# A change to a kernel

A Trainium2 kernel in Tile for eight cores. Each change is traced through the code before it is run; then its result is given, and at the end why.

## The inputs

From the reference program:

~~~python
kernel_name = 'mk_decoder_preln_d1_seqx_r4_4fdc66'
~~~

The reference program's inputs, by name, type and shape, before any split over the cores:

~~~text
x: bfloat16 [16, 256, 256]
ctx_1024: bfloat16 [16, 77, 256]
L0_attn_W: bfloat16 [256, 768]
L0_xattn_Wq: bfloat16 [256, 256]
L0_xattn_bq: bfloat16 [256]
L0_xattn_Wk: bfloat16 [256, 256]
L0_xattn_bk: bfloat16 [256]
L0_xattn_Wv: bfloat16 [256, 256]
L0_xattn_bv: bfloat16 [256]
L0_ffn_Wfc_s: bfloat16 [256, 1024]
L0_ffn_bfc_s: bfloat16 [1024]
L0_ffn_Wproj_s: bfloat16 [1024, 256]
L0_ffn_bproj_s: bfloat16 [256]
L0_ffn_Wr: bfloat16 [256, 8]
L0_ffn_Wfc: bfloat16 [8, 256, 1024]
L0_ffn_bfc: bfloat16 [8, 1024]
L0_ffn_Wproj: bfloat16 [8, 1024, 256]
L0_ffn_bproj: bfloat16 [8, 256]
~~~

## The kernel

This version passes the check below.

~~~python
import concourse.bass as bass
import concourse.tile as tile
from concourse import mybir
from concourse.libnrt import PhysicalAddress, get_dma_mask_from_physical
from concourse.masks import make_identity
from concourse.replica_groups import logical_to_physical_core_id
F32 = mybir.dt.float32
BF = mybir.dt.bfloat16
U32 = mybir.dt.uint32
I32 = mybir.dt.int32
ACT = mybir.ActivationFunctionType
ALU = mybir.AluOpType
AX = mybir.AxisListType
ET = mybir.EngineType
P = 128
NE = 8
NH = 8
def input_shard_spec():
    core = ("core_a", "core_b", "hbm")
    return {"x": (core, None, None), "ctx_1024": (core, None, None)}
ALT = {k: True for k in ("norm10", "norm11", "norm20", "norm21", "norm30", "norm31", "kT0", "kT1", "x10", "x11", "x20", "x21",
                          "evac100", "evac101", "evac110", "evac111", "evac200", "evac201", "evac210", "evac211",
                          "evac300", "evac301", "evac310", "evac311")}
ORDER = []
FILL = 24.0
CAP = 128
class Plan:
    @staticmethod
    def hop(a, b):
        if a == b:
            return 0.0 if a == "pe" else 0.13
        return 0.19 if "pe" in (a, b) else 0.145
    def __init__(self, bank_pools):
        self.steps, self.avail, self.banks = [], {}, bank_pools
        self.filler = None
    def ready(self, key, t):
        self.avail[key] = t
    def psum(self, name, shape, dt=F32, banks=None):
        return {"name": name, "shape": shape, "dt": dt, "banks": banks}
    def step(self, eng, cost, fn, r=(), w=(), pr=0.0):
        pr = ORDER[len(self.steps)] if len(self.steps) < len(ORDER) else pr
        self.steps.append({"e": eng, "c": cost, "fn": fn, "r": r, "w": w, "pr": pr})
    def emit(self):
        key = lambda k: ("psum", k["name"]) if isinstance(k, dict) else k
        last_w, readers, nbanks = {}, {}, len(self.banks)
        tiles, users = {}, {}
        for i, s in enumerate(self.steps):
            deps = set()
            s["t0"] = 0.0
            for k in s["r"]:
                k = key(k)
                assert k in last_w or k in self.avail, k
                deps.add(last_w.get(k))
                s["t0"] = max(s["t0"], self.avail.get(k, 0.0))
            for k in s["w"]:
                k = key(k)
                deps.add(last_w.get(k))
                deps.update(readers.get(k, ()))
            for k in s["r"]:
                readers.setdefault(key(k), []).append(i)
            for k in s["w"]:
                last_w[key(k)], readers[key(k)] = i, []
            s["deps"] = deps - {None, i}
            s["ps"] = [k for k in (*s["r"], *s["w"]) if isinstance(k, dict)]
            for k in s["ps"]:
                tiles[k["name"]] = k
                users.setdefault(k["name"], set()).add(i)
        tail = [0.0] * len(self.steps)
        for i in reversed(range(len(self.steps))):
            s = self.steps[i]
            tail[i] += s["c"]
            for d in s["deps"]:
                tail[d] = max(tail[d], tail[i] + self.hop(self.steps[d]["e"], s["e"]))
        end, start, free = {}, {}, {}
        bank_of, bank_free, left = {}, [0.0] * nbanks, {n: set(u) for n, u in users.items()}
        todo = set(range(len(self.steps)))
        while todo:
            cand = []
            for i in todo:
                s = self.steps[i]
                if not all(d in end for d in s["deps"]):
                    continue
                t = max(s["t0"], free.get(s["e"], 0.0))
                for d in s["deps"]:
                    t = max(t, end[d] + self.hop(self.steps[d]["e"], s["e"]))
                ok = True
                for k in s["ps"]:
                    if k["name"] not in bank_of:
                        av = [bank_free[b] for b in (k["banks"] or range(nbanks)) if bank_free[b] is not None]
                        ok = ok and bool(av)
                        t = max(t, min(av, default=0.0))
                if ok:
                    cand.append((t, i))
            assert cand, (bank_of, bank_free, [(self.steps[i]["e"], self.steps[i]["w"], self.steps[i]["ps"]) for i in todo if all(d in end for d in self.steps[i]["deps"])])
            t0, i0 = min(cand)
            e0 = self.steps[i0]["e"]
            t, i = min(((t, i) for t, i in cand if self.steps[i]["e"] == e0 and t <= t0 + 0.12),
                       key=lambda c: (self.steps[c[1]]["pr"], -tail[c[1]], c[1]))
            s = self.steps[i]
            for k in s["ps"]:
                if k["name"] not in bank_of:
                    b = min((b for b in (k["banks"] or range(nbanks)) if bank_free[b] is not None and bank_free[b] <= t),
                            key=lambda b: -bank_free[b])
                    bank_of[k["name"]], bank_free[b] = b, None
            start[i], end[i] = t, t + s["c"]
            free[s["e"]] = end[i]
            todo.remove(i)
            for k in s["ps"]:
                left[k["name"]].discard(i)
                if not left[k["name"]]:
                    left[k["name"]] = {-1}
                    bank_free[bank_of[k["name"]]] = max(end[u] for u in users[k["name"]]) + 0.19
        made = {}
        order = [(start[i], i, None) for i in start]
        if self.filler:
            pe = sorted((start[i], end[i]) for i in start if self.steps[i]["e"] == "pe")
            for (_, t), (u, _) in zip(pe, pe[1:]):
                if u - t > 0.2 and u < self.filler[1]:
                    order.append((t + 1e-6, -1, int((u - t) * 0.8 / 0.056)))
        for _, i, n in sorted(order, key=lambda o: o[0]):
            if i < 0:
                self.filler[0](n)
                continue
            s = self.steps[i]
            for k in s["ps"]:
                if k["name"] not in made:
                    made[k["name"]] = k["t"] = self.banks[bank_of[k["name"]]].tile(k["shape"], k["dt"], tag="b", name=k["name"])
            s["fn"]()
        return start, end
def kernel(tc, ins, outs):
    nc = tc.nc
    out = outs[0]
    with (
        tc.sbuf_pool(name="const", bufs=1) as cp,
        tc.sbuf_pool(name="work", bufs=1) as wp,
        tc.psum_pool(name="pb0", bufs=1) as pb0,
        tc.psum_pool(name="pb1", bufs=1) as pb1,
        tc.psum_pool(name="pb2", bufs=1) as pb2,
        tc.psum_pool(name="pb3", bufs=1) as pb3,
        tc.psum_pool(name="pb4", bufs=1) as pb4,
        tc.psum_pool(name="pb5", bufs=1) as pb5,
        tc.psum_pool(name="pacc", bufs=1) as pacc,
    ):
        pl = Plan([pb0, pb1, pb2, pb3, pb4, pb5])
        step, psum = pl.step, pl.psum
        mm, tr = nc.tensor.matmul, nc.tensor.transpose
        act, vec, pool = nc.scalar, nc.vector, nc.gpsimd
        def sb(name, shape, dt=F32):
            return wp.tile(shape, dt, name=name)
        x_sb = cp.tile([P, 2, 2, 256], BF, name="x_sb")
        wqkv = cp.tile([P, 2, 768], BF, name="wqkv")
        ctx = cp.tile([77, 2, 256], BF, name="ctx")
        wx = cp.tile([P, 3, 2, 256], BF, name="wx")
        nc.sync.dma_start(out=x_sb[:, 0], in_=ins["x"][0].rearrange("(p j) d -> p j d", j=2))
        nc.scalar.dma_start(out=wqkv[:], in_=ins["L0_attn_W"].rearrange("(c p) f -> p c f", p=P))
        nc.sync.dma_start(out=x_sb[:, 1], in_=ins["x"][1].rearrange("(p j) d -> p j d", j=2))
        nc.sync.dma_start(out=ctx[:], in_=ins["ctx_1024"].rearrange("b s d -> s b d"))
        for i, n in ((1, "L0_xattn_Wk"), (0, "L0_xattn_Wq"), (2, "L0_xattn_Wv")):
            nc.sync.dma_start(out=wx[:, i], in_=ins[n].rearrange("(c p) f -> p c f", p=P))
        nc.scalar.preload_act_table_set("natural_log_exp_and_others")
        zeros = cp.tile([P, 512], BF, name="zeros")
        nc.vector.memset(zeros[:], 0.0)
        eps = cp.tile([P, 1], F32, name="eps")
        nc.vector.memset(eps[:], 1e-5)
        ident = cp.tile([P, P], BF, name="ident")
        make_identity(nc, ident[:])
        ve = cp.tile([77, 2, 257], BF, name="ve")
        nc.vector.memset(ve[:, :, 256:257], 1.0)
        vv = wp.tile([P, 2, 2, 257], BF, name="vv")
        nc.vector.memset(vv[:, :, :, 256:257], 1.0)
        ones = cp.tile([P, P], BF, name="ones")
        nc.vector.memset(ones[:], 1.0)
        ones1 = ones[0:1, :]
        brow = cp.tile([76, P], BF, name="brow")
        nc.gpsimd.dma_start(out=brow[72:74, :], in_=ins["L0_xattn_bq"].rearrange("(t p) -> t p", p=P))
        nc.gpsimd.dma_start(out=brow[74:76, :], in_=ins["L0_xattn_bk"].rearrange("(t p) -> t p", p=P))
        nc.gpsimd.dma_start(out=brow[0:8, :], in_=ins["L0_ffn_bfc_s"].rearrange("(t p) -> t p", p=P))
        nc.gpsimd.dma_start(out=brow[8:72, :], in_=ins["L0_ffn_bfc"].rearrange("e (t p) -> (e t) p", p=P))
        bv = cp.tile([1, 256], BF, name="bv")
        nc.gpsimd.dma_start(out=bv[:], in_=ins["L0_xattn_bv"][None, :])
        wr = cp.tile([P, 2, NE], BF, name="wr")
        nc.gpsimd.dma_start(out=wr[:], in_=ins["L0_ffn_Wr"].rearrange("(c p) f -> p c f", p=P))
        b2 = cp.tile([NE, 256], BF, name="b2")
        nc.gpsimd.dma_start(out=b2[:], in_=ins["L0_ffn_bproj"][:, :])
        b2s = cp.tile([1, 2, 256], BF, name="b2s")
        for j in range(2):
            nc.gpsimd.dma_start(out=b2s[:, j], in_=ins["L0_ffn_bproj_s"][None, :])
        mhalf = cp.tile([P, 2], F32, name="mhalf")
        nc.gpsimd.memset(mhalf[:], -0.5)
        utri = cp.tile([P, P], BF, name="utri")
        nc.gpsimd.memset(utri[:], 1.0)
        nc.gpsimd.affine_select(out=utri[:], in_=utri[:], compare_op=ALU.is_gt, fill=0.0, base=0,
                                pattern=[[1, P]], channel_multiplier=-1)
        iob = cp.tile([P, 256], BF, name="iob")
        nc.gpsimd.iota(iob[:], pattern=[[1, 256]], base=0, channel_multiplier=0,
                       allow_small_or_imprecise_dtypes=True)
        iob1 = cp.tile([P, P], BF, name="iob1")
        nc.gpsimd.iota(iob1[:], pattern=[[1, P]], base=1, channel_multiplier=0,
                       allow_small_or_imprecise_dtypes=True)
        pos = cp.tile([P, 2], F32, name="pos")
        nc.gpsimd.iota(pos[:], pattern=[[P, 2]], base=0, channel_multiplier=1,
                       allow_small_or_imprecise_dtypes=True)
        info = cp.tile([P, 2, 2, NE, 2], BF, name="info")
        for b in range(2):
            nc.gpsimd.tensor_copy(info[:, b, :, :, 0], pos[:].unsqueeze(2).to_broadcast([P, 2, NE]))
        hts = [wp.tile([P, NH, P], BF, name=f"ht{i}") for i in range(3)]
        for i in range(3):
            nc.gpsimd.memset(hts[i][:], 0.0)
        w1 = [cp.tile([P, 2, 1024], BF, name=f"w1_{e}") for e in range(NE + 1)]
        w2 = [cp.tile([P, NH, 256], BF, name=f"w2_{e}") for e in range(NE + 1)]
        for e in range(NE + 1):
            s1 = ins["L0_ffn_Wfc_s"] if e == 0 else ins["L0_ffn_Wfc"][e - 1]
            s2 = ins["L0_ffn_Wproj_s"] if e == 0 else ins["L0_ffn_Wproj"][e - 1]
            nc.sync.dma_start(out=w1[e][:], in_=s1.rearrange("(c p) f -> p c f", p=P))
            nc.sync.dma_start(out=w2[e][:], in_=s2.rearrange("(t p) f -> p t f", p=P))
        for k, t in ((("x", 0), 2.35), (("x", 1), 4.6), ("wqkv", 3.9), ("ctx", 5.0), ("wk", 5.4), ("wq", 5.8), ("wv", 6.2),
                     ("brow", 7.2), ("bv", 10.4), ("wr", 13.6), ("b2", 15.2), ("b2s", 18.4), ("const", 9.5), ("ident", 2.9), ("expset", 2.3)):
            pl.ready(k, t)
        for e in range(NE + 1):
            pl.ready(("w1", e), 7.2 + 3.18 * e)
            pl.ready(("w2", e), 8.8 + 3.18 * e)
        xn = wp.tile([P, 2, 2, 256], BF, name="xn")
        xnT = [wp.tile([P, 2, 256], BF, name=f"xnT{b}") for b in range(2)]
        qT = [wp.tile([P, 2, 256], BF, name=f"qT{b}") for b in range(2)]
        kk = wp.tile([P, 2, 2, 256], BF, name="kk")
        kv = wp.tile([P, 2, 2, 257], BF, name="kv")
        x1 = wp.tile([P, 2, 2, 256], F32, name="x1")
        x2 = [wp.tile([P, 2, 256], F32, name=f"x2{b}") for b in range(2)]
        x2n = wp.tile([P, 2, 2, 256], BF, name="x2n")
        x2T = [wp.tile([P, 2, 256], BF, name=f"x2T{b}") for b in range(2)]
        x3n = [wp.tile([P, 2, 256], BF, name=f"x3n{b}") for b in range(2)]
        x3T = [wp.tile([P, 2, 256], BF, name=f"x3T{b}") for b in range(2)]
        yo = [wp.tile([P, 2, 256], BF, name=f"yo{b}") for b in range(2)]
        COLD, WARM = 1 / 1.9e3, 1 / 1.95e3
        def layernorm(n, b, src, skey, dst, dstT, pr, bf_src=False):
            st = sb(f"st{n}{b}", [P, 2, 6])
            mv = sb(f"mv{n}{b}", [P, 2, 2])
            rs = sb(f"rs{n}{b}", [P, 2])
            nm = sb(f"nm{n}{b}", [P, 1])
            for j in range(2):
                step("dve", 0.335, lambda j=j: vec.bn_stats(st[:, j], src[:, j]), [(*skey, j)], [("st", n, b, j)], pr)
            for j in range(2):
                step("dve", 0.075, lambda j=j: vec.bn_aggr(mv[:, j], st[:, j]), [("st", n, b, j)], [("mv", n, b, j)], pr)
            def rstd():
                act.activation(rs[:], mv[:, :, 1], ACT.Ln, bias=eps[:])
                act.activation(rs[:], rs[:], ACT.Exp, scale=-0.5)
            step("act", 0.36, rstd, [("mv", n, b, 0), ("mv", n, b, 1), "expset"], [("rs", n, b)], pr)
            step("dve", 0.23 if bf_src else 0.323,
                 lambda: vec.tensor_scalar(dst[:, 0], src[:, 0], mv[:, 0, 0:1], rs[:, 0:1], ALU.subtract, ALU.mult),
                 [("rs", n, b), ("mv", n, b, 0), (*skey, 0)], [("n", n, b, 0)], pr)
            if ALT[f"norm{n}{b}"]:
                step("dve", 0.07, lambda: vec.scalar_tensor_tensor(nm[:], mv[:, 1, 0:1], -1.0, rs[:, 1:2], ALU.mult, ALU.mult),
                     [("rs", n, b), ("mv", n, b, 1)], [("nm", n, b)], pr)
                step("act", 0.49, lambda: act.activation(dst[:, 1], src[:, 1], ACT.Identity, bias=nm[:], scale=rs[:, 1:2]),
                     [("rs", n, b), ("nm", n, b), (*skey, 1)], [("n", n, b, 1)], pr)
            else:
                step("act", 0.0, lambda: None, [("rs", n, b)], [("nm", n, b)], pr)
                step("dve", 0.23 if bf_src else 0.323,
                     lambda: vec.tensor_scalar(dst[:, 1], src[:, 1], mv[:, 1, 0:1], rs[:, 1:2], ALU.subtract, ALU.mult),
                     [("rs", n, b), ("mv", n, b, 1), (*skey, 1)], [("n", n, b, 1)], pr)
            for j in range(2):
                t = psum(f"lt{n}{b}{j}", [P, 2, P], BF)
                def tp(j=j, t=t):
                    for c in range(2):
                        tr(t["t"][:, c], dst[:, j, c * P:(c + 1) * P], ident[:])
                step("pe", 256 * COLD, tp, [("n", n, b, j), "ident"], [t], pr)
                if ALT[f"evac{n}{b}{j}"]:
                    step("act", 0.264, lambda j=j, t=t: act.copy(dstT[:, :, j * P:(j + 1) * P], t["t"][:]), [t], [("nT", n, b, j)], pr)
                else:
                    step("dve", 0.198, lambda j=j, t=t: vec.tensor_copy(dstT[:, :, j * P:(j + 1) * P], t["t"][:]), [t], [("nT", n, b, j)], pr)
        def elu1(name, n, dst, ps, view, dkey, pr):
            e = sb(f"e{name}", [P, n], BF)
            m = sb(f"m{name}", [P, n], BF)
            step("act", 0.051 + n / 1.2e3, lambda: act.activation(e[:], view(), ACT.Exp), [ps, "expset"], [("e", name)], pr)
            step("dve", 0.068 + n / 3.84e3, lambda: vec.tensor_scalar_min(m[:], e[:], 1.0), [("e", name)], [("m", name)], pr)
            step("dve", 0.068 + n / 0.96e3, lambda: vec.scalar_tensor_tensor(dst, view(), 1.0, m[:], ALU.add, ALU.max),
                 [ps, ("m", name)], [dkey], pr)
        def residual(name, op, z, zkey, src, skey, dst, dkey, pr):
            step("dve", 0.396, lambda: vec.scalar_tensor_tensor(dst[:, 0], op["t"][:, 0], z[:, 0:1], src[:, 0], ALU.mult, ALU.add),
                 [op, zkey, (*skey, 0)], [(*dkey, 0)], pr)
            if ALT[name]:
                t = sb(f"t{name}", [P, 256])
                step("act", 0.36, lambda: act.mul(t[:], op["t"][:, 1], z[:, 1:2]), [op, zkey], [("t", name)], pr)
                step("pool", 0.45, lambda: pool.tensor_add(dst[:, 1], t[:], src[:, 1]), [("t", name), (*skey, 1)], [(*dkey, 1)], pr)
            else:
                step("act", 0.0, lambda: None, [zkey], [("t", name)], pr)
                step("dve", 0.396, lambda: vec.scalar_tensor_tensor(dst[:, 1], op["t"][:, 1], z[:, 1:2], src[:, 1], ALU.mult, ALU.add),
                     [op, zkey, (*skey, 1)], [(*dkey, 1)], pr)
        def attn(b, pr):
            layernorm(1, b, x_sb[:, b], ("xs", b), xn[:, b], xnT[b], pr, True)
            qp = psum(f"qp{b}", [P, 2, 256])
            def qmm():
                for dc in range(2):
                    for Dc in range(2):
                        mm(qp["t"][:, dc], wqkv[:, Dc, dc * P:(dc + 1) * P], xnT[b][:, Dc], start=Dc == 0, stop=Dc == 1)
            for j in range(2):
                kp = psum(f"kp{b}{j}", [P, 512])
                def kmm(j=j, kp=kp):
                    for Dc in range(2):
                        mm(kp["t"][:], xnT[b][:, Dc, j * P:(j + 1) * P], wqkv[:, Dc, 256:768], start=Dc == 0, stop=Dc == 1)
                step("pe", 1024 * COLD, kmm, [("nT", 1, b, j), "wqkv"], [kp], pr)
                elu1(f"k{b}{j}", 256, kk[:, b, j], kp, lambda kp=kp: kp["t"][:, 0:256], ("kk", b, j), pr)
                step("act", 0.264, lambda j=j, kp=kp: act.copy(vv[:, b, j, 0:256], kp["t"][:, 256:512]), [kp], [("vv", b, j)], pr)
            step("pe", 1024 * COLD, qmm, [("nT", 1, b, 0), ("nT", 1, b, 1), "wqkv"], [qp], pr + 0.01)
            elu1(f"q{b}", 512, qT[b][:].rearrange("p a b -> p (a b)"), qp, lambda: qp["t"][:].rearrange("p a b -> p (a b)"), ("qT", b), pr)
            for dc in range(2):
                vp = psum(f"vp{b}{dc}", [P, 257])
                def kvmm(dc=dc, vp=vp):
                    for j in range(2):
                        mm(vp["t"][:], kk[:, b, j, dc * P:(dc + 1) * P], vv[:, b, j], start=j == 0, stop=j == 1)
                step("pe", 514 * COLD, kvmm, [("kk", b, 0), ("kk", b, 1), ("vv", b, 0), ("vv", b, 1)], [vp], pr)
                step("act", 0.265, lambda dc=dc, vp=vp: act.copy(kv[:, b, dc], vp["t"][:]), [vp], [("kv", b, dc)], pr)
            op = psum(f"op{b}", [P, 2, 256])
            dp = psum(f"dp{b}", [P, 2])
            z = sb(f"z{b}", [P, 2])
            def den():
                for j in range(2):
                    for dc in range(2):
                        mm(dp["t"][:, j:j + 1], qT[b][:, dc, j * P:(j + 1) * P], kv[:, b, dc, 256:257], start=dc == 0, stop=dc == 1)
            def rz():
                vec.tensor_scalar_add(z[:], dp["t"][:], 1e-6)
                vec.reciprocal(z[:], z[:])
            step("pe", 0.25, den, [("qT", b), ("kv", b, 0), ("kv", b, 1)], [dp], pr)
            step("dve", 0.27, rz, [dp], [("z", b)], pr)
            for j in range(2):
                def num(j=j):
                    for dc in range(2):
                        mm(op["t"][:, j], qT[b][:, dc, j * P:(j + 1) * P], kv[:, b, dc, 0:256], start=dc == 0, stop=dc == 1)
                step("pe", 512 * COLD, num, [("qT", b), ("kv", b, 0), ("kv", b, 1)], [op], pr)
            residual(f"x1{b}", op, z, ("z", b), x_sb[:, b], ("xs", b), x1[:, b], ("x1", b), pr)
        for b in range(2):
            for j in range(2):
                pl.ready(("xs", b, j), 2.4 if b == 0 else 4.7)
        ctxT = cp.tile([P, 2, 2, 77], BF, name="ctxT")
        wqT = cp.tile([P, 2, 256], BF, name="wqT")
        bcol = cp.tile([P, 76], F32, name="bcol")
        bqc = cp.tile([P, 2], BF, name="bqc")
        bk16 = cp.tile([P, 2], F32, name="bk16")
        kT = cp.tile([P, 2, 154], BF, name="kT")
        mT = cp.tile([P, 2, 154], BF, name="mT")
        crow = cp.tile([1, 154], BF, name="crow")
        def context(pr):
            for b in range(2):
                t = psum(f"ct{b}", [P, 2, 78], BF)
                def tp(b=b, t=t):
                    for c in range(2):
                        tr(t["t"][:, c, 0:77], ctx[:, b, c * P:(c + 1) * P], ident[0:77, 0:77])
                step("pe", 154 * COLD, tp, ["ctx", "ident"], [t], pr)
                step("act", 0.18, lambda b=b, t=t: act.copy(ctxT[:, :, b], t["t"][:, :, 0:77]), [t], [("ctxT", b)], pr)
            t = psum("wqt", [P, 2, 2, P], BF)
            def tq():
                for dc in range(2):
                    for Dc in range(2):
                        tr(t["t"][:, dc, Dc], wx[:, 0, Dc, dc * P:(dc + 1) * P], ident[:])
            step("pe", 512 * COLD, tq, ["wq", "ident"], [t], pr)
            step("act", 0.48, lambda: act.copy(wqT[:].rearrange("p a b -> p (a b)"), t["t"][:].rearrange("p a b c -> p (a b c)")), [t], ["wqT"], pr)
            tb = psum("bt", [P, 76], BF)
            step("pe", 76 * COLD, lambda: tr(tb["t"][:], brow[:], ident[0:76, 0:76]), ["brow", "ident"], [tb], pr)
            step("act", 0.12, lambda: act.copy(bcol[:], tb["t"][:]), [tb], ["bcol"], pr)
            step("pool", 0.13, lambda: pool.tensor_copy(bqc[:], bcol[:, 72:74]), ["bcol"], ["bqc"], pr)
            step("pool", 0.13, lambda: pool.tensor_scalar_mul(bk16[:], bcol[:, 74:76], 1.0 / 16), ["bcol"], ["bk16"], pr)
            for dc in range(2):
                kp = psum(f"ktp{dc}", [P, 154])
                def kmm(dc=dc, kp=kp):
                    for Dc in range(2):
                        mm(kp["t"][:], wx[:, 1, Dc, dc * P:(dc + 1) * P], ctxT[:, Dc].rearrange("p b s -> p (b s)"), start=Dc == 0, stop=Dc == 1)
                step("pe", 308 * COLD, kmm, ["wk", ("ctxT", 0), ("ctxT", 1)], [kp], pr)
                if ALT[f"kT{dc}"]:
                    step("act", 0.28, lambda dc=dc, kp=kp: act.activation(kT[:, dc], kp["t"][:], ACT.Identity, bias=bk16[:, dc:dc + 1], scale=1.0 / 16),
                         [kp, "bk16"], [("kT", dc)], pr)
                else:
                    step("dve", 0.285, lambda dc=dc, kp=kp: vec.tensor_scalar(kT[:, dc], kp["t"][:], bcol[:, 74 + dc:75 + dc], 1.0 / 16, ALU.add, ALU.mult),
                         [kp, "bcol"], [("kT", dc)], pr)
            mp = psum("mp", [P, 2, 154])
            def mmm():
                for Dc in range(2):
                    for dc in range(2):
                        mm(mp["t"][:, Dc], wqT[:, dc, Dc * P:(Dc + 1) * P], kT[:, dc], start=dc == 0, stop=dc == 1)
            step("pe", 616 * COLD, mmm, ["wqT", ("kT", 0), ("kT", 1)], [mp], pr)
            step("act", 0.31, lambda: act.copy(mT[:], mp["t"][:]), [mp], ["mT"], pr)
            cr = psum("cr", [1, 154])
            def crm():
                for dc in range(2):
                    mm(cr["t"][:], bqc[:, dc:dc + 1], kT[:, dc], start=dc == 0, stop=dc == 1)
            step("pe", 0.4, crm, ["bqc", ("kT", 0), ("kT", 1)], [cr], pr)
            step("act", 0.18, lambda: act.copy(crow[:], cr["t"][:]), [cr], ["crow"], pr)
            for b in range(2):
                vp = psum(f"vep{b}", [77, 256])
                def vmm(b=b, vp=vp):
                    for Dc in range(2):
                        mm(vp["t"][:], ctxT[:, Dc, b], wx[:, 2, Dc], start=Dc == 0, stop=False)
                    mm(vp["t"][:], ones1[:, 0:77], bv[:], start=False, stop=True)
                step("pe", 0.86, vmm, ["wv", "bv", ("ctxT", b)], [vp], pr + 0.02)
                step("act", 0.264, lambda b=b, vp=vp: act.copy(ve[:, b, 0:256], vp["t"][:]), [vp], [("ve", b)], pr + 0.02)
        def xattn(b, pr):
            layernorm(2, b, x1[:, b], ("x1", b), x2n[:, b], x2T[b], pr)
            sp = psum(f"sp{b}", [P, 2, 77])
            mx = sb(f"mx{b}", [P, 2])
            aa = sb(f"aa{b}", [P, 2, 77], BF)
            aT = sb(f"aT{b}", [77, 2, P], BF)
            for j in range(2):
                def smm(j=j):
                    for Dc in range(2):
                        mm(sp["t"][:, j], x2T[b][:, Dc, j * P:(j + 1) * P], mT[:, Dc, b * 77:(b + 1) * 77], start=Dc == 0, stop=False)
                    mm(sp["t"][:, j], ones1, crow[:, b * 77:(b + 1) * 77], start=False, stop=True)
                step("pe", 0.41, smm, [("nT", 2, b, j), "mT", "crow"], [sp], pr)
            step("dve", 0.225, lambda: vec.tensor_reduce(mx[:], sp["t"][:], axis=AX.X, op=ALU.max, negate=True), [sp], [("mx", b)], pr)
            for j in range(2):
                step("act", 0.208, lambda j=j: act.activation(aa[:, j], sp["t"][:, j], ACT.Exp, bias=mx[:, j:j + 1]),
                     [sp, ("mx", b), "expset"], [("aa", b, j)], pr)
            t = psum(f"at{b}", [77, 2, P], BF)
            def ta(j):
                tr(t["t"][:, j], aa[:, j], ident[:])
            for j in range(2):
                step("pe", 0.2, lambda j=j: ta(j), [("aa", b, j)], [t], pr)
            step("dve", 0.198, lambda: vec.tensor_copy(aT[:], t["t"][:]), [t], [("aT", b)], pr)
            op = psum(f"xo{b}", [P, 2, 256])
            dp = psum(f"xd{b}", [P, 2])
            z = sb(f"xz{b}", [P, 2])
            def den():
                for j in range(2):
                    mm(dp["t"][:, j:j + 1], aT[:, j], ve[:, b, 256:257], start=True, stop=True)
            def num():
                for j in range(2):
                    mm(op["t"][:, j], aT[:, j], ve[:, b, 0:256], start=True, stop=True)
            step("pe", 0.2, den, [("aT", b)], [dp], pr)
            step("pe", 512 * COLD, num, [("aT", b), ("ve", b)], [op], pr)
            step("dve", 0.075, lambda: vec.reciprocal(z[:], dp["t"][:]), [dp], [("xz", b)], pr)
            residual(f"x2{b}", op, z, ("xz", b), x1[:, b], ("x1", b), x2[b], ("x2", b), pr)
        acc = [pacc.tile([P, 2, 256], F32, name=f"acc{b}") for b in range(2)]
        pm = [wp.tile([P, 2, NE, P], BF, name=f"pm{b}") for b in range(2)]
        psh, ash, dsh, rts = {}, {}, {}, {}
        cfull = sb("cfull", [1, 2, NE])
        over = sb("over", [1, 1], I32)
        rks = {}
        cnts = [sb(f"cnt{b}", [1, NE], I32) for b in range(2)]
        gTs = [wp.tile([NE, 2, P], BF, name=f"gT{b}") for b in range(2)]
        def router(b, pr):
            layernorm(3, b, x2[b], ("x2", b), x3n[b], x3T[b], pr)
            lp = psum(f"lp{b}", [P, 2, NE])
            m8 = sb(f"m8{b}", [P, 2, NE])
            i8 = sb(f"i8{b}", [P, 2, NE], U32)
            i2 = sb(f"i2{b}", [P, 2, 2], BF)
            oh = sb(f"oh{b}", [P, 2, 2, NE], BF)
            sel = sb(f"sel{b}", [P, 2, NE], BF)
            d = sb(f"d{b}", [P, 2])
            rk1 = sb(f"rk1{b}", [P, 2, NE])
            cnt = cnts[b]
            gg = sb(f"gg{b}", [P, 2, 2])
            og = sb(f"og{b}", [P, 2, 2, NE])
            gb = sb(f"gb{b}", [P, 2, NE], BF)
            def lmm(j):
                for Dc in range(2):
                    mm(lp["t"][:, j], x3T[b][:, Dc, j * P:(j + 1) * P], wr[:, Dc], start=Dc == 0, stop=Dc == 1)
            for j in range(2):
                step("pe", 0.06, lambda j=j: lmm(j), [("nT", 3, b, j), "wr"], [lp], pr)
            for j in range(2):
                step("dve", 0.14, lambda j=j: vec.max(m8[:, j], lp["t"][:, j]), [lp], [("m8", b, j)], pr)
            for j in range(2):
                step("dve", 0.14, lambda j=j: vec.max_index(i8[:, j], m8[:, j], lp["t"][:, j]), [lp, ("m8", b, j)], [("i8", b, j)], pr)
            step("dve", 0.07, lambda: vec.tensor_copy(i2[:], i8[:, :, 0:2]), [("i8", b, 0), ("i8", b, 1)], [("i2", b)], pr)
            step("dve", 0.102, lambda: vec.tensor_tensor(oh[:], iob[:, 0:NE].unsqueeze(1).unsqueeze(1).to_broadcast([P, 2, 2, NE]),
                                                         i2[:].unsqueeze(3).to_broadcast([P, 2, 2, NE]), op=ALU.is_equal),
                 [("i2", b), "const"], [("oh", b)], pr)
            step("dve", 0.08, lambda: vec.tensor_add(sel[:], oh[:, :, 0], oh[:, :, 1]), [("oh", b)], [("sel", b)], pr)
            rk = psum(f"rk{b}", [P, 3, NE])
            def rmm():
                mm(rk["t"][:, 0], utri[:], sel[:, 0], start=True, stop=True)
                mm(rk["t"][:, 1], utri[:], sel[:, 1], start=True, stop=False)
                mm(rk["t"][:, 1], ones[:], sel[:, 0], start=False, stop=True)
                mm(rk["t"][:, 2], ones[:], sel[:, 0], start=True, stop=False)
                mm(rk["t"][:, 2], ones[:], sel[:, 1], start=False, stop=True)
            step("pe", 0.15, rmm, [("sel", b), "const"], [rk], pr)
            step("dve", 0.075, lambda: vec.tensor_scalar(cnt[:], rk["t"][0:1, 2], 1.0, 128.0, ALU.max, ALU.min), [rk], [("cnt", b)], pr)
            step("dve", 0.075, lambda: vec.tensor_copy(cfull[:, b], rk["t"][0:1, 2]), [rk], [("cfull", b)], pr + 0.4)
            rks[b] = rk1
            step("dve", 0.085, lambda: vec.scalar_tensor_tensor(rk1[:], rk["t"][:, 0:2], 1.0, sel[:], ALU.add, ALU.mult), [rk, ("sel", b)], [("rk1", b)], pr)
            for e in range(NE):
                on_dve = b == 0 and e < 3
                def pmk(e=e, on_dve=on_dve):
                    for j in range(2):
                        (vec if on_dve else pool).tensor_scalar(pm[b][:, j, e], iob1[:], rk1[:, j, e:e + 1], None, ALU.is_equal)
                step("dve" if on_dve else "pool", 0.33 if on_dve else 1.15, pmk, [("rk1", b), "const"], [("pm", b, e)], pr + 0.1 + 0.01 * e)
            step("dve", 0.07, lambda: vec.tensor_sub(d[:], m8[:, :, 0], m8[:, :, 1]), [("m8", b, 0), ("m8", b, 1)], [("d", b)], pr + 0.05)
            rts[b] = (d, oh, gg, og, gb)
        def shapes(b, pr):
            cnt = cnts[b]
            def shp(et, eng, sh):
                for h in range(2):
                    _, vals = nc.values_load_multi_w_load_instructions(
                        cnt[:, 4 * h:4 * h + 4], engines=(et,), min_val=1, max_val=128,
                        skip_runtime_bounds_check_because="clamped to 1..128 by the tensor_scalar that writes them")
                    hs = [eng.shape_register(b * NE + 4 * h + i) for i in range(4)]
                    eng.move_shape(hs, [[(1, r), (P, 2)] if eng is nc.vector else [(1, r)] for r in vals])
                    for i in range(4):
                        sh[b, 4 * h + i] = hs[i]
            for k, et, eng, sh in (("pe", ET.PE, nc.tensor, psh), ("act", ET.Activation, nc.scalar, ash), ("dve", ET.DVE, nc.vector, dsh)):
                step(k, 0.4, lambda et=et, eng=eng, sh=sh: shp(et, eng, sh), [("cnt", b), "gelu"], [("sh", k, b)], pr)
        def gates(b, gp):
            d, oh, gg, og, gb = rts[b]
            step("act", 0.1, lambda: act.activation(d[:], d[:], ACT.Tanh, scale=0.5), [("d", b), "gelu"], [("ed", b)], gp)
            step("dve", 0.07, lambda: vec.tensor_scalar(gg[:, :, 0], d[:], 0.5, 0.5, ALU.mult, ALU.add), [("ed", b)], [("g0", b)], gp)
            step("dve", 0.07, lambda: vec.tensor_scalar(gg[:, :, 1], d[:], -0.5, 0.5, ALU.mult, ALU.add), [("ed", b)], [("g1", b)], gp)
            step("dve", 0.1, lambda: vec.tensor_tensor(og[:], oh[:], gg[:].unsqueeze(3).to_broadcast([P, 2, 2, NE]), op=ALU.mult),
                 [("g0", b), ("g1", b), ("oh", b)], [("og", b)], gp)
            step("dve", 0.085, lambda: vec.tensor_add(gb[:], og[:, :, 0], og[:, :, 1]), [("og", b)], [("gbv", b)], gp)
            step("dve", 0.077, lambda: vec.tensor_copy(info[:, b, :, :, 1], gb[:]), [("gbv", b), "const"], [("gb", b)], gp)
            t = psum(f"gt{b}", [NE, 2, P], BF, (0, 1))
            def tg():
                for j in range(2):
                    tr(t["t"][:, j], gb[:, j], ident[:])
            step("pe", 0.4, tg, [("gbv", b)], [t], gp + 1)
            step("dve", 0.198, lambda: vec.tensor_copy(gTs[b][:], t["t"][:]), [t], [("gT", b)], gp + 1)
        hs = [sb(f"hs{b}", [P, NH, 256], BF) for b in range(2)]
        fw1, fw2, fh = sb("fw1", [P, 2, 1024], BF), sb("fw2", [P, NH, 256], BF), sb("fh", [P, NH, 256], BF)
        def shared(b, pr):
            step("pe", 0.4, lambda: mm(acc[b][:], ones1, b2s[:], start=True, stop=False), ["b2s", "gelu"], [("acc", b)], pr)
            for hp in range(NH // 2):
                ps = psum(f"sf{b}{hp}", [P, 2, 256], F32, FC1B)
                def f1(hp=hp, ps=ps):
                    for k in range(2):
                        ht = 2 * hp + k
                        for Dc in range(2):
                            mm(ps["t"][:, k], w1[0][:, Dc, ht * P:(ht + 1) * P], x3T[b][:, Dc], start=Dc == 0, stop=Dc == 1)
                step("pe", 1024 * WARM, f1, [("nT", 3, b, 0), ("nT", 3, b, 1), ("w1", 0)], [ps], pr)
                for k in range(2):
                    ht = 2 * hp + k
                    step("act", 0.358, lambda ht=ht, k=k, ps=ps: act.activation(hs[b][:, ht], ps["t"][:, k], ACT.Gelu_apprx_tanh, bias=bcol[:, ht:ht + 1]),
                         [ps, "bcol", "gelu"], [("hs", b, ht)], pr)
            def gb2():
                for j in range(2):
                    mm(acc[b][:, j], gTs[b][:, j], b2[:], start=False, stop=False)
            step("pe", 512 * WARM, gb2, [("gT", b), "b2"], [("acc", b)], pr + 0.05)
            for ht in range(NH):
                def f2(ht=ht):
                    for j in range(2):
                        mm(acc[b][:, j], hs[b][:, ht, j * P:(j + 1) * P], w2[0][:, ht], start=False, stop=False)
                step("pe", 512 * WARM, f2, [("hs", b, ht), ("w2", 0)], [("acc", b)], pr + 0.05)
        def overflow(pr):
            step("dve", 0.1, lambda: vec.tensor_reduce(over[:], cfull[:].rearrange("p b e -> p (b e)"), axis=AX.X, op=ALU.max),
                 [("cfull", 0), ("cfull", 1)], ["over"], pr)
            def branch():
                ov = nc.values_load(over[:], min_val=0, max_val=256,
                                    skip_runtime_bounds_check_because="a count of the 256 tokens of one batch")
                with tc.If(ov > CAP):
                    gr = sb("gr", [P, 2, 2, NE])
                    gc = sb("gc", [P, 2, 2])
                    bc = sb("bc", [P, NH])
                    for b in range(2):
                        vec.scalar_tensor_tensor(gr[:, b], rks[b][:], float(CAP), rts[b][4][:], ALU.is_gt, ALU.mult)
                    with tc.For_i(0, NE, 1) as e:
                        nc.sync.dma_start(out=fw1[:], in_=ins["L0_ffn_Wfc"][bass.ds(e, 1)].rearrange("o (c p) f -> p (o c) f", p=P))
                        nc.sync.dma_start(out=fw2[:], in_=ins["L0_ffn_Wproj"][bass.ds(e, 1)].rearrange("o (t p) f -> p (o t) f", p=P))
                        vec.tensor_copy(bc[:], bcol[:, bass.ds(e * NH + NH, NH)])
                        for b in range(2):
                            vec.tensor_copy(gc[:, b], gr[:, b, :, bass.ds(e, 1)].rearrange("p j o -> p (j o)"))
                        for b in range(2):
                            for ht in range(NH):
                                ps = pb2.tile([P, 256], F32, tag="b", name="ovf")
                                for Dc in range(2):
                                    mm(ps[:], fw1[:, Dc, ht * P:(ht + 1) * P], x3T[b][:, Dc], start=Dc == 0, stop=Dc == 1)
                                act.activation(fh[:, ht], ps[:], ACT.Gelu_apprx_tanh, bias=bc[:, ht:ht + 1])
                            for j in range(2):
                                ps = pb3.tile([P, 256], F32, tag="b", name="ovy")
                                for ht in range(NH):
                                    mm(ps[:], fh[:, ht, j * P:(j + 1) * P], fw2[:, ht], start=ht == 0, stop=ht == NH - 1)
                                vec.scalar_tensor_tensor(x2[b][:, j], ps[:], gc[:, b, j:j + 1], x2[b][:, j], ALU.mult, ALU.add)
            step("pe", 0.5, branch, ["over", ("gb", 0), ("gb", 1)] + [("hs", b, ht) for b in range(2) for ht in range(NH)], ["x2f"], pr)
        R = 4
        xss = [sb(f"xs{i}", [P, 2, P], BF) for i in range(R)]
        tgs = [sb(f"tg{i}", [P, 2]) for i in range(R)]
        gs = [sb(f"g{i}", [P, 256], BF) for i in range(R)]
        yts = [sb(f"yt{i}", [P, 2, P], BF) for i in range(R)]
        yss = [sb(f"ys{i}", [P, 256], BF) for i in range(R)]
        for i in range(R):
            pool.memset(yts[i][:], 0.0)
        def unit(b, e, pr):
            u = b * NE + e
            i = u % R
            xs, tg, g, yt, ys, hT = xss[i], tgs[i], gs[i], yts[i], yss[i], hts[u % 3]
            xg = psum(f"xg{u}", [P, 258], F32, (0,))
            def gather():
                r = psh[b, e]
                for Dc in range(2):
                    for j in range(2):
                        mm(xg["t"][:, Dc * P:(Dc + 1) * P].shape_from_register(r), x3n[b][:, j, Dc * P:(Dc + 1) * P],
                           pm[b][:, j, e].shape_from_register(r), start=j == 0, stop=j == 1)
                for j in range(2):
                    mm(xg["t"][:, 256:258], pm[b][:, j, e], info[:, b, j, e], start=j == 0, stop=j == 1)
            step("pe", 0.2, gather, [("n", 3, b, 0), ("n", 3, b, 1), ("pm", b, e), ("gb", b), ("sh", "pe", b), "gelu"], [xg], pr - 1.5)
            step("dve", 0.2, lambda: vec.tensor_copy(xs[:].shape_from_register(dsh[b, e]),
                                                     xg["t"][:, 0:256].rearrange("p (a b) -> p a b", a=2).shape_from_register(dsh[b, e])),
                 [xg, ("sh", "dve", b)], [("xsu", i)], pr - 1.5)
            step("dve", 0.07, lambda: vec.tensor_copy(tg[:], xg["t"][:, 256:258]), [xg], [("tg", i)], pr - 1)
            step("dve", 0.256, lambda: vec.tensor_scalar(g[:], iob[:], tg[:, 0:1], tg[:, 1:2], ALU.is_equal, ALU.mult), [("tg", i)], [("g", i)], pr)
            for hq in range(2):
                ps = psum(f"f{u}{hq}", [P, 4, P], F32, FC1B)
                def f1(hq=hq, ps=ps):
                    r = psh[b, e]
                    for k in range(4):
                        ht = 4 * hq + k
                        for Dc in range(2):
                            mm(ps["t"][:, k].shape_from_register(r), w1[e + 1][:, Dc, ht * P:(ht + 1) * P],
                               xs[:, Dc].shape_from_register(r), start=Dc == 0, stop=Dc == 1)
                step("pe", 0.28, f1, [("xsu", i), ("w1", e + 1), ("sh", "pe", b)], [ps], pr)
                def gl(hq=hq, ps=ps):
                    ra = ash[b, e]
                    for k in range(4):
                        ht = 4 * hq + k
                        c = (e + 1) * 8 + ht
                        act.activation(hT[:, ht].shape_from_register(ra), ps["t"][:, k].shape_from_register(ra),
                                       ACT.Gelu_apprx_tanh, bias=bcol[:, c:c + 1])
                step("act", 0.8, gl, [ps, "bcol", "gelu", ("sh", "act", b)], [("hT", u % 3, hq)], pr)
            yp = psum(f"y{u}", [P, 2, P], F32, (1, 0))
            def f2():
                r = psh[b, e]
                for dc in range(2):
                    for ht in range(NH):
                        mm(yp["t"][:, dc].shape_from_register(r), w2[e + 1][:, ht, dc * P:(dc + 1) * P],
                           hT[:, ht].shape_from_register(r), start=ht == 0, stop=ht == NH - 1)
            step("pe", 0.56, f2, [("hT", u % 3, 0), ("hT", u % 3, 1), ("w2", e + 1)], [yp], pr)
            step("dve", 0.2, lambda: vec.tensor_copy(yt[:].shape_from_register(dsh[b, e]), yp["t"][:].shape_from_register(dsh[b, e])), [yp], [("yt", i)], pr)
            yq = psum(f"q{u}", [P, 2, P], BF, (1, 0))
            def ty():
                for dc in range(2):
                    tr(yq["t"][:, dc], yt[:, dc], ident[:])
            step("pe", 256 * WARM, ty, [("yt", i)], [yq], pr)
            step("dve", 0.198, lambda: vec.tensor_copy(ys[:], yq["t"][:].rearrange("p a b -> p (a b)")), [yq], [("ys", i)], pr)
            last = e == NE - 1
            def comb():
                for j in range(2):
                    mm(acc[b][:, j], g[:, j * P:(j + 1) * P], ys[:], start=False, stop=last and j == 1)
            step("pe", 512 * WARM, comb, [("g", i), ("ys", i)], [("acc", b)], pr)
        rcv = wp.tile([P, 2, 8, 512], BF, name="rcv")
        ov = out.rearrange("(r b) (p j) d -> b r p j d", r=8, j=2)
        def send(cc, b, j0, j1):
            for arm in tc.SwitchCoreId([ET.Pool, ET.SP], n=256):
                lgc = arm.logical
                rank = lgc % 8
                me = int(arm) % 128
                if rank:
                    dst = logical_to_physical_core_id(lgc - rank, arm.node_id_4) % 128
                    pa = PhysicalAddress.from_phys(dst, node_id=arm.node_id_4)
                    cc.remote_dma(rcv[:, b, rank, j0 * 256:j1 * 256], yo[b][:, j0:j1].rearrange("p j d -> p (j d)"), remote_sem=cc.sems[b + j0], pid=pa.pnc,
                                  routing_id=pa.rid, dma_engine_mask=get_dma_mask_from_physical(me, dst))
                else:
                    if b == 0:
                        cc.wait_entry_barrier(synchronizes=[rcv[:]])
                    nc.sync.dma_start(out=ov[b, 0, :, j0:j1], in_=yo[b][:, j0:j1])
                    total = 0
                    for r in range(1, 8):
                        s = logical_to_physical_core_id(lgc + r, arm.node_id_4) % 128
                        total += bin(get_dma_mask_from_physical(s, me)).count("1")
                    cc.wait_inc(cc.sems[b + j0], total, acquire=[rcv[:, b, :, j0 * 256:j1 * 256]])
                    for j in range(j0, j1):
                        nc.sync.dma_start(out=ov[b, 1:8, :, j].rearrange("r p d -> p r d"), in_=rcv[:, b, 1:8, j * 256:j * 256 + 256])
        FC1B = (2, 3, 4, 5)
        def warmup(n):
            for _ in range(n):
                mm(acc[1][:, 0, 0:P], zeros[:, 0:P], zeros[:, 0:P], start=True, stop=True)
        step("pe", 3.4, lambda: warmup(30), [], [("acc", 1)], -1.0)
        pl.filler = (warmup, FILL)
        PB = 0.0
        PC = 0.2
        attn(0, 0.0)
        context(PC)
        xattn(0, 0.0)
        router(0, 0.0)
        attn(1, PB)
        xattn(1, PB)
        router(1, PB)
        step("act", 1.3, lambda: act.preload_act_table_set("gelu_apprx_tanh_and_others"), [], ["expset", "gelu"], 1.0)
        gates(0, 1.5)
        gates(1, 1.7)
        shapes(0, 2.5)
        shapes(1, 3.6)
        shared(0, 2.0)
        shared(1, 3.0)
        overflow(3.9)
        for b in range(2):
            for e in range(NE):
                unit(b, e, 4.0 + b * NE + e)
            for j in range(2):
                step("dve", 0.35, lambda b=b, j=j: vec.tensor_add(yo[b][:, j], acc[b][:, j], x2[b][:, j]), [("acc", b), "x2f"], [("yo", b, j)], 4.0 + b * NE + NE)
            if b == 0:
                step("pool", 0.0, lambda: send(cc, 0, 0, 2), [("yo", 0, 0), ("yo", 0, 1)], ["send"], 4.0 + NE)
            else:
                for j in range(2):
                    step("pool", 0.0, lambda j=j: send(cc, 1, j, j + 1), [("yo", 1, j)], ["send"], 4.0 + 2 * NE)
        with (
            tc.collective(replica_groups=[list(range(8))], shared_outs=[rcv[:]], sems=3) as cc,
            tc.manual_schedule(),
        ):
            pl.emit()
~~~

## The check

Each version is built for the chip and then run in the instruction-level simulator with its race detector on. The run must end, and the outputs must be finite and agree with the reference within bounds. A version can fail by a data race, a semaphore race, a deadlock, NaN or inf, wrong values, a read of memory that it has not written, or a refusal by the build. The simulator fills memory that was never written with NaN and refuses most reads of bytes that still belong to an earlier tile. Tile gives a tile its slot at its first write; tiles of one tag take their slots in the order in which the code first writes them, while other ready work may be reordered; a deadlock over slots is found when the kernel is built.

## Change 1, to the kernel above

~~~diff
--- before.py
+++ after.py
@@ -22,7 +22,7 @@
                           "evac100", "evac101", "evac110", "evac111", "evac200", "evac201", "evac210", "evac211",
                           "evac300", "evac301", "evac310", "evac311")}
 ORDER = []
-FILL = 24.0
+FILL = 31.0
 CAP = 128
 class Plan:
     @staticmethod
@@ -115,8 +115,8 @@
         if self.filler:
             pe = sorted((start[i], end[i]) for i in start if self.steps[i]["e"] == "pe")
             for (_, t), (u, _) in zip(pe, pe[1:]):
-                if u - t > 0.2 and u < self.filler[1]:
-                    order.append((t + 1e-6, -1, int((u - t) * 0.8 / 0.056)))
+                if u - t > 0.12 and u < self.filler[1]:
+                    order.append((t + 1e-6, -1, int((u - t) * 0.9 / 0.056)))
         for _, i, n in sorted(order, key=lambda o: o[0]):
             if i < 0:
                 self.filler[0](n)
@@ -495,7 +495,7 @@
                     for i in range(4):
                         sh[b, 4 * h + i] = hs[i]
             for k, et, eng, sh in (("pe", ET.PE, nc.tensor, psh), ("act", ET.Activation, nc.scalar, ash), ("dve", ET.DVE, nc.vector, dsh)):
-                step(k, 0.4, lambda et=et, eng=eng, sh=sh: shp(et, eng, sh), [("cnt", b), "gelu"], [("sh", k, b)], pr)
+                step(k, 0.9 if k == "pe" else 0.4, lambda et=et, eng=eng, sh=sh: shp(et, eng, sh), [("cnt", b), "gelu"], [("sh", k, b)], pr)
         def gates(b, gp):
             d, oh, gg, og, gb = rts[b]
             step("act", 0.1, lambda: act.activation(d[:], d[:], ACT.Tanh, scale=0.5), [("d", b), "gelu"], [("ed", b)], gp)
@@ -530,12 +530,12 @@
             def gb2():
                 for j in range(2):
                     mm(acc[b][:, j], gTs[b][:, j], b2[:], start=False, stop=False)
-            step("pe", 512 * WARM, gb2, [("gT", b), "b2"], [("acc", b)], pr + 0.05)
+            step("pe", 512 * WARM, gb2, [("gT", b), "b2"], [("acc", b)], 5.4 + 8 * b)
             for ht in range(NH):
                 def f2(ht=ht):
                     for j in range(2):
                         mm(acc[b][:, j], hs[b][:, ht, j * P:(j + 1) * P], w2[0][:, ht], start=False, stop=False)
-                step("pe", 512 * WARM, f2, [("hs", b, ht), ("w2", 0)], [("acc", b)], pr + 0.05)
+                step("pe", 512 * WARM, f2, [("hs", b, ht), ("w2", 0)], [("acc", b)], 5.5 + 8 * b + 0.3 * ht)
         def overflow(pr):
             step("dve", 0.1, lambda: vec.tensor_reduce(over[:], cfull[:].rearrange("p b e -> p (b e)"), axis=AX.X, op=ALU.max),
                  [("cfull", 0), ("cfull", 1)], ["over"], pr)
@@ -565,7 +565,7 @@
                                 for ht in range(NH):
                                     mm(ps[:], fh[:, ht, j * P:(j + 1) * P], fw2[:, ht], start=ht == 0, stop=ht == NH - 1)
                                 vec.scalar_tensor_tensor(x2[b][:, j], ps[:], gc[:, b, j:j + 1], x2[b][:, j], ALU.mult, ALU.add)
-            step("pe", 0.5, branch, ["over", ("gb", 0), ("gb", 1)] + [("hs", b, ht) for b in range(2) for ht in range(NH)], ["x2f"], pr)
+            step("pe", 0.9, branch, ["over", ("gb", 0), ("gb", 1), ("sh", "pe", 0), ("sh", "pe", 1)], ["x2f"], pr)
         R = 4
         xss = [sb(f"xs{i}", [P, 2, P], BF) for i in range(R)]
         tgs = [sb(f"tg{i}", [P, 2]) for i in range(R)]
@@ -673,10 +673,10 @@
         gates(0, 1.5)
         gates(1, 1.7)
         shapes(0, 2.5)
-        shapes(1, 3.6)
+        shapes(1, 2.6)
         shared(0, 2.0)
         shared(1, 3.0)
-        overflow(3.9)
+        overflow(3.05)
         for b in range(2):
             for e in range(NE):
                 unit(b, e, 4.0 + b * NE + e)
~~~

### Trace

1. The hunks in order.
- `FILL` goes from 24.0 to 31.0. It bounds the times at which filler matmuls on `acc[1]` may be placed.
- The filler gap threshold goes from 0.2 to 0.12 and the count factor from 0.8 to 0.9. Same target, `acc[1][:, 0, 0:P]`.
- The modelled cost of the "pe" `shapes` step becomes 0.9. The order moves, and bank choices and filler counts can move with it.
- `gb2` and `f2` of `shared` get priorities 5.4 + 8b and 5.5 + 8b + 0.3ht.
- `branch` loses its 16 `("hs", b, ht)` reads, gains the two `("sh","pe",·)` reads, and costs 0.9. It touches `pb2` and `pb3` tag "b", `fw1`, `fw2`, `fh`, `x2`.
- `shapes(1, 2.6)` and `overflow(3.05)`: earlier priorities.

2. Fillers. `warmup` issues `mm(acc[1][:, 0, 0:P], ..., start=True, stop=True)`. The Trainium skill's PSUM page states that a first matmul clears the written bits of the whole bank on its quadrants. Question: can a filler land after `mm(acc[1][:], ones1, b2s[:], start=True, stop=False)`? That would lose the bias and any partial sum. Filler entries are appended after the model has run, so no dependency protects them. Only the times do.

3. The init of `acc[1]` needs "gelu", which the table load writes after every "expset" reader, the last being `rstd` of LN3 for b=1. A hand walk of b=0 without contention: statistics at 2.4, `kmm` near 5.8, `qT` near 8.6, `x1` near 11, LN2's `rstd` near 12, `x2` near 18, LN3's `rstd` ending near 19.3. Batch 1 starts at 4.7 and shares engines carrying roughly 17 µs of work each, so its `rstd` ends around 23 to 26. The 1.3 load puts "gelu" at about 24.5 to 27.5; call it tg.

4. From tg the `acc[1]` init is itself a candidate, so a PE gap over 0.12 comes only after it has been placed. Ready PE work from tg: two inits (0.8), four `f1` of `shared(0)` (about 2.1), `shapes(0)` (0.9), then `f2` steps as `hs` arrives (0.26 each), `shapes(1)`, `f1` of `shared(1)`, `branch`. That covers some 6 µs or more, which reaches about 31. A filler after the init is possible but not established by this estimate. This stays open as a risk.

5. `gb2` and `f2` priorities. All carry `w=[("acc", b)]`, so `deps.add(last_w.get(k))` chains them in program order: init, `gb2`, `f2` 0 to 7, then the `comb` steps. The last, `e == NE - 1` with j == 1, still carries `stop`. `yo` reads ("acc", b), so it follows the last `comb`. Accumulation order is unchanged, and `hs[b]` has a declared writer for each `ht`. Closed by the key chain.

6. `branch` data operands. Inside: `x3T[b]`, `bcol`, `rks[b]`, `rts[b][4]` (`gb`), `gr`, `gc`. `gb` is ordered through ("gb", b). `cfull` is ordered through `over`, declared to come from both batches. `rk1` is written before `gates` uses the router's later results in program text, and Tile tracks the real access in any case. `x2[b]` is written under "x2f", which the `yo` adds read. `fh` is separate from `hs`, so losing the `hs` reads exposes no shared SBUF buffer. The SBUF data side closes.

7. `branch` PSUM operands. The body takes `ps = pb2.tile([P, 256], F32, tag="b", name="ovf")` and `ps = pb3.tile(..., name="ovy")`. Both pools have `bufs=1`, and the model's `Plan` hands out the same slots: `FC1B = (2, 3, 4, 5)` is the bank list of `sf{b}{hp}` and `f{u}{hq}`. The `branch` step has no PSUM dict in `r` or `w`, so `s["ps"]` is empty and the model does not wait for banks 2 and 3. Question: what kept those banks empty at the branch? For the shared tiles it was the removed list, `[("hs", b, ht) for b in range(2) for ht in range(NH)]`. Every `hs` is the output of a Gelu reading an `sf` tile, so all eight `sf` tiles were finished before the branch was emitted.

8. Now the timing of the new branch. It needs `over`, both `gb`, and both PE shape loads. After tg, batch 1 still has LN3's normalize, transposes, logits, `max`, `max_index`, `rmm` and `cnt`, about 4 to 4.5 µs; then `shapes(1)` takes 0.9. The branch becomes ready near tg + 5.5 to 6.5.

9. The state of banks 2 to 5 then. Each `sf` tile costs PE 1024/1950 = 0.525 and ACT 2 × 0.358 = 0.716. Sixteen Gelus take 5.7 µs of ACT, and ACT also has LN3's norm (0.49), two evacuations (0.53), two tanh and two shape loads (0.8). ACT finishes the shared Gelus at about tg + 8 to 9. So at about tg + 6 several Gelus remain, while PE has run ahead and filled the banks.

10. The priority rule makes this systematic. `f1` of `shared(1)` has 3.0 and the branch 3.05, so a free bank among 2 to 5 goes to an `f1` first. The branch is chosen chiefly when `f1` has no bank, that is, when banks 2, 3, 4 and 5 are all held by unread `sf` tiles. If the `f1` steps are exhausted instead, their last tiles are still waiting for ACT.

11. Emission follows `sorted(order, ...)` on start time under `tc.manual_schedule()`. The Gelus on the open tiles start later than the branch, so they come after it in ACT's stream. The `If` body contains `act.activation(fh[:, ht], ps[:], ...)`, so ACT takes part in the block, which Tile schedules as one unit. The first write of `ovf` needs pb2's only slot, whose release depends on the `sf` tile's Gelu. That Gelu sits behind the block on ACT, and the block sits behind the release. The cycle exists whether or not `ov > CAP` holds at run time, because slots are settled at build.

12. Could the open tiles be only in banks 4 and 5? Bank choice is `key=lambda b: -bank_free[b]`, the most recently freed, over all four. Four tiles in a row rotate through all of them, and bank 2 or 3 alone is enough to close the cycle. An escape needs ACT to have cleared both, which the backlog in step 9 speaks against.

13. Unit tiles `f{u}{hq}` use the same banks at priority 4.0 and above. They lose to the branch at 3.05, so they add little here.

14. Weighing. The slot cycle at `ovf`/`ovy` would be met at build, ahead of any numeric effect. The filler risk in step 4 comes second, since it appears only in simulation. The exact model times are estimated by hand, which leaves some room for a pass. The forecast is a deadlock over the `pb2`/`pb3` slot.

Verdict before the run: it deadlocks (chance of passing: 27 in 100).

### Result

The version deadlocked.

~~~text
concourse.bass_interp.DeadlockException: Deadlock detected!
Tile ovf_1123 (needed by I-1100, BassTileConditionalBlock from kernel.py::545) is waiting for a slot of tag 'b' of pool 'pb2' (bufs=1); all of that tag's slots are held by sf12_1079.
If the tiles on a line above must be live at the same time, raise bufs= for their tag or give some of them another tag.
Core 0, ins I-1227, InstActivation from kernel.py::528 deadlocked waiting for instruction I-1100, BassTileConditionalBlock from kernel.py::545 to start in instruction I-1227
Core 0, ins I-1228, InstActivation from kernel.py::528 deadlocked waiting for instruction I-1227, InstActivation from kernel.py::528 to start in instruction I-1228
Core 0, ins I-1229, InstTensorScalarPtr from kernel.py::482 deadlocked waiting for instruction I-1100, BassTileConditionalBlock from kernel.py::545 to start in instruction I-1229
Core 0, ins I-1230, InstTensorScalarPtr from kernel.py::482 deadlocked waiting for instruction I-1229, InstTensorScalarPtr from kernel.py::482 to start in instruction I-1230
Core 0, ins I-1231, InstActivation from kernel.py::528 deadlocked waiting for instruction I-1228, InstActivation from kernel.py::528 to start in instruction I-1231
Core 0, ins I-1233, InstMatmult from kernel.py::586 deadlocked waiting for instruction I-1100, BassTileConditionalBlock from kernel.py::545 to start in instruction I-1233
Core 0, ins I-1234, InstMatmult from kernel.py::586 deadlocked waiting for instruction I-1233, InstMatmult from kernel.py::586 to start in instruction I-1234
Core 0, ins I-1235, InstMatmult from kernel.py::586 deadlocked waiting for instruction I-1234, InstMatmult from kernel.py::586 to start in instruction I-1235
Core 0, ins I-1236, InstMatmult from kernel.py::58
~~~

## Trying a fix

Steps 7 to 11 found it: `ovf_1123`, needed by conditional block I-1100, waits for pb2's one slot, held by `sf12_1079`; that tile's Gelu is likely among I-1227, I-1228 and I-1231, queued behind the block. The model must reserve banks 2 and 3 for the branch.

~~~diff
--- before.py
+++ after.py
@@ -115,6 +115,7 @@
         if self.filler:
             pe = sorted((start[i], end[i]) for i in start if self.steps[i]["e"] == "pe")
+            lim = min([self.filler[1]] + [start[i] for i in start if ("acc", 1) in self.steps[i]["w"] and self.steps[i]["r"]])
             for (_, t), (u, _) in zip(pe, pe[1:]):
-                if u - t > 0.12 and u < self.filler[1]:
+                if u - t > 0.12 and u <= lim:
                     order.append((t + 1e-6, -1, int((u - t) * 0.9 / 0.056)))
         for _, i, n in sorted(order, key=lambda o: o[0]):
@@ -540,4 +541,6 @@
             step("dve", 0.1, lambda: vec.tensor_reduce(over[:], cfull[:].rearrange("p b e -> p (b e)"), axis=AX.X, op=ALU.max),
                  [("cfull", 0), ("cfull", 1)], ["over"], pr)
+            ovf = psum("ovf", [P, 256], F32, (2,))
+            ovy = psum("ovy", [P, 256], F32, (3,))
             def branch():
                 ov = nc.values_load(over[:], min_val=0, max_val=256,
@@ -557,14 +560,14 @@
                         for b in range(2):
                             for ht in range(NH):
-                                ps = pb2.tile([P, 256], F32, tag="b", name="ovf")
+                                ps = ovf["t"]
                                 for Dc in range(2):
                                     mm(ps[:], fw1[:, Dc, ht * P:(ht + 1) * P], x3T[b][:, Dc], start=Dc == 0, stop=Dc == 1)
                                 act.activation(fh[:, ht], ps[:], ACT.Gelu_apprx_tanh, bias=bc[:, ht:ht + 1])
                             for j in range(2):
-                                ps = pb3.tile([P, 256], F32, tag="b", name="ovy")
+                                ps = ovy["t"]
                                 for ht in range(NH):
                                     mm(ps[:], fh[:, ht, j * P:(j + 1) * P], fw2[:, ht], start=ht == 0, stop=ht == NH - 1)
                                 vec.scalar_tensor_tensor(x2[b][:, j], ps[:], gc[:, b, j:j + 1], x2[b][:, j], ALU.mult, ALU.add)
-            step("pe", 0.9, branch, ["over", ("gb", 0), ("gb", 1), ("sh", "pe", 0), ("sh", "pe", 1)], ["x2f"], pr)
+            step("pe", 0.9, branch, ["over", ("gb", 0), ("gb", 1), ("sh", "pe", 0), ("sh", "pe", 1)], ["x2f", ovf, ovy], pr)
         R = 4
         xss = [sb(f"xs{i}", [P, 2, P], BF) for i in range(R)]
~~~

The plan now places the branch only after every user of the earlier tiles in banks 2 and 3, shared or unit ones; no `hs` reads return. The `lim` bound closes step 4: no filler can follow the bias matmul on `acc[1]`. The two tiles reuse their pools' slots, adding no bank. Risks: the branch may move among the units, and one PSUM tile made outside the `If` now serves all loop passes, as `fh` does in SBUF. Chance of passing: 80 in 100.

The patched version passed the check.

The run confirms that the slot deadlock is gone. Neither it nor any other run tests the `lim` hunk alone, and the patched version was not run on a chip. The patch cures the fault; it gives up an early start whenever banks 2 and 3 are not both free. "The model must reserve banks 2 and 3" is too strong: one tile `[P, 2, 256]` fills one bank, and its halves could serve as `ovf` and `ovy`.

## Why change 1 failed

The deciding rule is in the message: the block needs the slot of a tile first written inside it before it can start. Apart from its read and write keys, `Plan.emit` keeps a bank's earlier users ahead of a step only if the step lists a PSUM tile, and `branch` listed none. Before change 1, the reads `("hs", b, ht)` of both batches stood in for that: they put the branch after the Gelus that read every `sf` tile.

On a chip. The build stops while the instructions are being ordered, so no program exists and nothing reaches a chip.

The trace in hindsight. The forecast was right. Steps 7 to 11 decided it: no PSUM entry on the branch step, the removed `hs` reads as the protection of the shared tiles, and later Gelus stuck behind the block. Step 12's "bank 2 or 3 alone is enough" fits the message, but its "Four tiles in a row rotate through all of them" does not follow from the rule it quotes: a bank freed between two tiles is the most recently freed one and can be taken again at once. Four tiles fill four banks only if none of these tiles frees its bank in between. Of step 10's two cases the message suggests the second, with the `f1` steps exhausted, and not the one it calls chief: the first matmul listed as waiting for the block, I-1233 at line 586, belongs to `gather` and not to an `f1` of `shared`.

Step 6 is false in "before `gates` uses the router's later results in program text, and Tile tracks the real access in any case" as a closing reason for `rk1`: program text does not fix the emitted order, and Tile tracks accesses in the order in which they are emitted. `rk1` has no key on the branch. What puts it ahead is priority: it and `cfull` become ready together on "dve" once `rk` is written, at `pr` against `pr + 0.4`, and `over` follows `cfull`.

Step 13's "They lose to the branch at 3.05" holds only once the branch is ready, since priority compares ready steps. A unit's `f1` may take bank 2 or 3 before that, and the `hs` reads alone would not guard against it. The patched version does, because it reserves the banks themselves.

Steps 3, 4, 8 and 9 rest on hand-estimated times. The filler doubt of step 4 is unsettled for the failing version, whose build stopped first. The patched version bounds fillers by `lim`, no later than the start of `acc[1]`'s init, so it lacks that fault.

To carry over. When a change removes reads from a step or moves it earlier, check every tile its body allocates from a pool whose slots other steps use: if the planner does not list that tile, find what had kept the slots' earlier users ahead of the step, and whether it still does.
